# Group-normalised self-attention with residual over 16 images, scores in seven products

A Trainium2 kernel in raw Bass, and a series of changes to it. Each change is traced through the code, then its result is given.

For each of 16 images the kernel normalises the input, forms the scores through seven block products (`PRODUCTS`), takes a softmax with its maximum subtracted, multiplies by the values, and adds the scaled result to the shifted input, in DRAM except where `whole_output` adds it in `xs` for the last image. Most matmul operands are split into a high and a low part, and `three` issues three matmuls per product. The Tensor engine writes the eight PSUM banks of `ring`; the Scalar engine copies products out and makes the high parts, the Vector engine makes the low parts, sums and maxima, and GpSimd does the all-reduces and the accumulating stores. `stage` is reused for the input copy, the blocks and the scores. Semaphores alone order the engines: `s_unit` counts finished Tensor tiles, and semaphores such as `s_p1`, `s_c11` and `s_scaled` announce that a copy, a score tile or a scaled output is done.

## The inputs

The reference program's inputs, by name, type and shape:

~~~text
x: float32 [16, 512, 32, 32]
L0_conv_gn_w: float32 [512]
L0_conv_gn_b: float32 [512]
L0_conv_qkv_w: float32 [1536, 512]
L0_conv_qkv_b: float32 [1536]
L0_conv_out_w: float32 [512, 512]
L0_conv_out_b: float32 [512]
~~~

## The kernel

This version passes the check below. Parts that the changes do not touch are left out, as marked.

~~~python
from contextlib import ExitStack
import numpy as np
import concourse.bass as bass
from concourse import mybir
FP32 = mybir.dt.float32
FP32R = mybir.dt.float32r
ALU = mybir.AluOpType
ACT = mybir.ActivationFunctionType
AX = mybir.AxisListType
P = 128
B, C, H, W = 16, 512, 32, 32
N = H * W
GROUPS = 32
EPS = 1e-5
SCALE = 1.0 / float(C) ** 0.5
CT = C // P
MT = N // P
HALF = 512
NB = N // HALF
DMA = 16
FIRST_T, T_UNITS, S_UNITS, V_UNITS, REST = 8, 14, 28, 8, 44
def unit(b, stage):
    before = 0 if b == 0 else FIRST_T + REST + (b - 1) * (T_UNITS + REST)
    t = FIRST_T if b == 0 else T_UNITS
    return before + {"T": 0, "S": t, "V": t + S_UNITS, "A": t + S_UNITS + V_UNITS}[stage]
T_ORDER = [(0, 1), (1, 1), (2, 1), (3, 1), (0, 0), (1, 0), (2, 0), (3, 0)]
A22, S1, A11, S2, S3, A12, S4 = range(7)
PRODUCTS = [(A11, "b11"), (A12, "b21"), (S1, "t1"), (S2, "t2"), (S3, "t3"), (A22, "t4"), (S4, "b22")]
P_A11, P_A12, P_S1, P_S2, P_S3, P_A22, P_S4 = range(7)
T_PRODUCTS = [P_A11, P_S1, P_S2, P_A12, P_S3, P_A22, P_S4]
T_BANK = {P_A11: 2, P_S2: 2, P_S3: 2, P_A22: 2, P_A12: 0, P_S1: 4, P_S4: 4}
G_PLACE = {A11: 0, A12: 1, S1: 2, S2: 3, S3: 4}
G_TILE = {A22: 8, S4: 9}
T_SUM = {S1: (1, 4), S2: (2, 5), S3: (3, 6), S4: (7, 8)}
T_SPLIT = {A22: 0, A11: 2, A12: 4, S1: 6, S2: 8, S3: 10, S4: 12}
H_SPLIT = ({"t1": 1, "t3": 2, "t2": 3, "t4": 4}, {"t1": 1, "t2": 2, "t3": 3, "t4": 4})
SPLIT_AT = {A11: (1, 2), A22: (3, 5), A12: (4, 6), S1: (7,), S2: (8,), S3: (9,), S4: (10,)}
def splits(b):
    return 0 if b == 0 else 14 + (b - 1) * 10
def split_done(b, a):
    return T_SPLIT[a] + 2 if b == 0 else splits(b) + SPLIT_AT[a][-1]
BQ, BK, BV, GW, GB, BO = (CT * i for i in range(6))
def attention_kernel(nc, x, wq, wk, wv, wo_t, cols, block_avg, out):
# ... lines 44 to 47 left out
    with ctx:
        def sb(name, shape, dt=FP32):
            return ctx.enter_context(nc.sbuf_tensor(name, shape, dt))
        def sem(name):
            return ctx.enter_context(nc.semaphore(name))
# ... lines 53 to 79 left out
        stats_d = nc.dram_tensor("stats_d", (C, NB * 6), FP32).ap()
        pair_d = nc.dram_tensor("pair_d", (C, 2), FP32).ap()
        sum_row, inv_row = (nc.dram_tensor(n, (NB, HALF), FP32).ap() for n in ("sum_row", "inv_row"))
        bias_row = nc.dram_tensor("bias_row", (1, N), FP32).ap()
        g_dram = nc.dram_tensor("g_dram", (2, P, 2, C), FP32).ap()
        ring = ctx.enter_context(nc.psum_tensor("ring", [P, 8, HALF], FP32))
# ... lines 86 to 91 left out
        def h_pair(kb, half):
            at = 4 * kb + half
            return stage[:, at:at + 3:2, :]
# ... lines 95 to 97 left out
        def t_part(t, a, kk, count=1):
            at = 10 + 2 * a + kk
            return t[:, at, :] if count == 1 else t[:, at:at + count, :]
        def t_pair(a):
            return stage[:, t_at[a]:t_at[a] + 2, :]
        def g_rows(t, i):
            return t[:, i // 2:i // 2 + 3:2, i % 2, :]
        def g_block(t_g, t_r, a, kk, o):
            if a in G_PLACE:
                return t_g[:, G_PLACE[a], kk, o * P:(o + 1) * P]
            at = kk * (C // 2) + o * P
            return t_r[:, G_TILE[a], at:at + P]
        g_full = {"a11": stage[:, 4, :], "a12": stage[:, 5, :], "a21": stage[:, 6, :], "a22": stage[:, 7, :],
                  S1: inv[:, :], S2: spare[:, :], S3: all_max[:, :], S4: stage[:, 4, :]}
        def g_place(t_g, t_r, a):
            return t_g[:, G_PLACE[a], :, :].rearrange("p a n -> p (a n)") if a in G_PLACE else t_r[:, G_TILE[a], :]
        def moving(t_h, t_r, name, kk):
            if name[0] == "t":
                return t_r[:, 2 * (int(name[1]) - 1) + kk, :]
            kb, half = int(name[1]) - 1, int(name[2]) - 1
            return t_h[:, 2 * kb + kk, half * HALF:(half + 1) * HALF]
        def v_part(t, m):
            return t[:, 8 + m, :]
        def p_tiles(t, nb, m, count=1):
            at = 16 * nb + m
            return t[:, at:at + count, :]
# ... lines 124 to 141 left out
        s_vec, s_vec_sb = sem("weight_vector_done"), sem("weight_vectors_copied")
        s_unit = sem("unit_done")
        s_stats, s_aggr = sem("stats_done"), sem("channel_stats_done")
        s_affine = sem("affine_step")
# ... lines 146 to 152 left out
        s_dot, s_dotall = sem("key_dot_step"), sem("key_dot_all")
        s_bias_out, s_bias_in, s_kb = sem("key_bias_in_dram"), sem("key_bias_spread"), sem("keybias_done")
        s_a21 = sem("a21_copied")
        s_tsum, s_thi, s_tlo = sem("t_part_summed"), sem("t_part_hi_done"), sem("t_part_lo_done")
        s_tp1, s_tu2, s_tu3, s_ta12 = (sem(f"t_{n}_copied") for n in ("first_product", "second_sum", "third_sum", "a12"))
        s_ta11, s_ta22, s_ta21, s_tsums = sem("t_a11_done"), sem("t_a22_done"), sem("t_a21_done"), sem("t_sums_done")
        s_gsum, s_ghi, s_glo = sem("g_block_summed"), sem("g_sum_hi_done"), sem("g_sum_lo_done")
        s_a22_out, s_s4_out, s_gload = sem("g_a22_in_dram"), sem("g_s4_in_dram"), sem("g_blocks_loaded")
        s_vused = sem("first_v_tiles_used")
        s_p1, s_p2, s_p3 = sem("first_product_copied"), sem("second_sum_copied"), sem("third_sum_copied")
        s_c11, s_c12, s_c21, s_c22 = (sem(f"scores{q}_done") for q in ("11", "12", "21", "22"))
        s_vhi, s_vlo = sem("v_hi_done"), sem("v_lo_done")
        s_rmax = [sem(f"max_step{nb}") for nb in range(NB)]
# ... lines 166 to 168 left out
        s_sum_out, s_sum_in = sem("sums_in_dram"), sem("sums_spread")
        s_own, s_inv_out, s_inv = sem("own_sums_inverted"), sem("inverses_in_dram"), sem("inverses_spread")
        s_shifted = sem("input_shifted")
        s_sent = [sem(f"shifted_input_stored{k}") for k in range(CT)]
        s_scaled = sem("output_scaled")
        s_added = [sem(f"output_added{y}") for y in range(4)]
        s_whole, s_last = sem("last_output_whole"), sem("last_output_stored")
        s_carrier = sem("wait_carrier")
        NORM, GSTEP = 8, 8
        def lone_wait(eng, which, count):
            eng.wait_ge(which, count)
            eng.sem_inc(s_carrier, 1)
        def t_bank_free_at(b, bank):
            if b == 0:
                j = t_bank.index(bank)
                return (s_a21, j + 1) if j < 2 else (s_tsum, (1, 4, 3, 6, 7, 8)[j - 2])
            if bank < 6:
                return (s_ta11, s_ta12, s_ta21)[bank // 2], (b - 1) * 2 + bank % 2 + 1
            return s_scaled, (b - 1) * 8 + bank + 1
        block = ctx.enter_context(nc.Block())
        @block.sync
        def _(sp):
            for k in range(CT):
                for side in range(2):
                    sp.dma_start(raw[0][:, 2 * k + side, :], w_v[0][side][:, k, :]).then_inc(s_w[0][k], DMA)
                if k == 0:
                    sp.dma_start(col[:, :], cols).then_inc(s_col, DMA)
            for k in range(CT):
                sp.dma_start(xs[:, k, :], x_v[0, :, k, :]).then_inc(s_x[k], DMA)
            sp.dma_start(avg[:, :], block_avg).then_inc(s_avg, DMA)
            for k in range(CT):
                for side in range(2):
                    sp.dma_start(raw[1][:, 2 * k + side, :], w_v[1][side][:, k, :]).then_inc(s_w[1][k], DMA)
            def key_bias(b):
                sp.wait_ge(s_dotall, b + 1)
                sp.dma_start(bias_row[:, :], h_full[0:1, 1, :]).then_inc(s_bias_out, DMA)
                sp.wait_ge(s_bias_out, (b + 1) * DMA)
                if b > 0:
                    sp.wait_ge(s_kb, b)
                with nc.allow_non_contiguous_dma(reason="1024 numbers"):
                    sp.dma_start(key_raw[:, :], bias_row[0, :].rearrange("(m p) -> p m", p=P)).then_inc(s_bias_in, DMA)
            def group_stats(n):
# ... lines 211 to 214 left out
                if n > 1:
                    sp.wait_ge(s_scaled, (n - 1) * 8)
                else:
                    sp.wait_ge(s_glo, 1)
                sp.dma_start(of_group[:, :], stats_d.rearrange("(g q) e -> g (q e)", g=GROUPS)).then_inc(s_stats_in, DMA)
# ... lines 220 to 223 left out
            def own_sums(b, nb):
                sp.wait_ge(s_allsum, b * 2 + nb + 1)
                sp.dma_start(sum_row[nb:nb + 1, :], stage[0:1, 8 * nb + 1, :]).then_inc(s_sum_out, DMA)
                sp.wait_ge(s_sum_out, (b * 2 + nb + 1) * DMA)
                sp.dma_start(own_sum[:, :], sum_row[nb, :].rearrange("(p f) -> p f", p=P)).then_inc(s_sum_in, DMA)
            def spread_inverses(b, nb):
# ... lines 230 to 232 left out
                if b + nb > 0:
                    sp.wait_ge(s_scaled, b * 8 + nb * CT)
                else:
                    sp.wait_ge(s_glo, 1)
# ... lines 237 to 269 left out
        def _(pe):
            def three(ps_out, st_hi, st_lo, m_hi, m_lo, first, last, goes_on=False):
                nc.tensor.matmul(ps_out, st_hi, m_hi, start=first, stop=False, skip_group_check=goes_on)
                nc.tensor.matmul(ps_out, st_hi, m_lo, start=False, stop=False, skip_group_check=goes_on)
                return nc.tensor.matmul(ps_out, st_lo, m_hi, start=False, stop=last, skip_group_check=goes_on)
            def weight_vector(v, dst):
                pe.wait_ge(s_rows_sum[v // 2], DMA)
                for i in range(CT):
                    a = nc.tensor.matmul(dst[:, i:i + 1], weighted[v][:, i * P:(i + 1) * P], ones[:, :],
                                         start=True, stop=True)
                a.then_inc(s_vec, 1)
            def product_high(w, k, banks, tiles=range(CT)):
                pe.wait_ge(s_whi[w], k + 1)
                for i in tiles:
                    nc.tensor.matmul(ring[:, banks[i], :], w_hi[w][:, 2 * k, i * P:(i + 1) * P], w_hi[w][:, 2 * k + 1, :],
                                     start=k == 0, stop=False)
# ... lines 286 to 295 left out
            def first_mean():
                pe.wait_ge(s_avg, DMA)
                pe.wait_ge(s_aggr, CT)
                nc.tensor.matmul(ps_mean, avg[:, :], mv[:, :, 0], start=True, stop=True).then_inc(s_mean, 1)
            def first_vectors():
                pe.wait_ge(s_norm, 5)
                pe.wait_ge(s_ones, 1)
                weight_vector(0, ps_kd)
                weight_vector(1, ps_tb)
            def zero_products(count):
                for _ in range(count):
                    nc.tensor.matmul(ring[:, 7, :], zeros[:, 0:P], zeros[:, 0:HALF], start=True, stop=True)
            pe.wait_ge(s_zero, 1)
            zero_products(9)
# ... lines 310 to 323 left out
            product_low(1, 1, u_bank)
            for k in (2, 3):
                product_high(1, k, u_bank)
                product_low(1, k, u_bank)
            def t_bank_free(j):
                if j < 3:
                    pe.wait_ge(s_prod_lo[0], CT)
                elif j < 7:
                    pe.wait_ge(s_prod_lo[1], (1, CT, 2, 3)[j - 3])
                else:
                    pe.wait_ge(s_vec_sb, 3)
            def t_bank_read(b, bank):
                pe.wait_ge(*t_bank_free_at(b, bank))
            def first_t_units():
                def step(j, k):
                    i, half = T_ORDER[j]
                    here, cs = slice(half * HALF, (half + 1) * HALF), slice(i % 2 * P, (i % 2 + 1) * P)
                    block = k // 2 + 2 * (i // 2)
                    return three(ring[:, t_bank[j], :], g_hi[:, block, k % 2, cs], g_lo[:, block, k % 2, cs],
                                 h_hi[:, k, here], h_lo[:, k, here], k == 0, k == CT - 1)
                t_bank_free(0)
                for k in range(CT):
                    pe.wait_ge(s_hlo, k + 1)
                    for j in range(3):
                        a = step(j, k)
                        if k == CT - 1:
                            a.then_inc(s_unit, 1)
                    if k == 0:
                        first_vectors()
                for j in range(3, 8):
                    if j == 6:
                        pe.wait_ge(s_vec_sb, 2)
                        weight_vector(2, ps_ob)
                    t_bank_free(j)
                    for k in range(CT):
                        a = step(j, k)
                    a.then_inc(s_unit, 1)
            def t_products(b):
                for p in T_PRODUCTS:
                    a, name = PRODUCTS[p]
                    opens = p in (P_A11, P_A12, P_S1)
                    if p == P_A11:
                        pe.wait_ge(s_hlo, b * CT + 2)
                    elif p == P_A12:
                        pe.wait_ge(s_hlo, b * CT + 4)
                    elif name[0] == "t":
                        pe.wait_ge(s_hplo, b * 4 + H_SPLIT[1][name])
                    if b == 1 and p == P_S1:
                        pe.wait_ge(s_glo, 4)
                    if p == P_A22:
                        pe.wait_ge(s_gload, (b - 1) * 2 * DMA + 2 * DMA)
                    for o in range(2):
                        if opens:
                            pe.wait_ge(s_scaled, (b - 1) * 8 + T_BANK[p] + o + 1)
                        elif p == P_S2:
                            pe.wait_ge(s_tp1, (b - 1) * 2 + o + 1)
                        elif p == P_S3:
                            pe.wait_ge(s_tu2, (b - 1) * 2 + o + 1)
                        elif p == P_A22:
                            pe.wait_ge(s_tu3, (b - 1) * 2 + o + 1)
                        else:
                            pe.wait_ge(s_ta22, (b - 1) * 2 + o + 1)
                        for kk in range(2):
                            m = three(ring[:, T_BANK[p] + o, :], g_block(g_hi, r_hi, a, kk, o),
                                      g_block(g_lo, r_lo, a, kk, o), moving(h_hi, r_hi, name, kk),
                                      moving(h_lo, r_lo, name, kk), opens and kk == 0, kk == 1, not opens)
                        m.then_inc(s_unit, 1)
            def score_products(b):
                for p, (a, name) in enumerate(PRODUCTS):
                    own_bank = p in (P_A12, P_S1, P_S4)
                    for i in range(CT):
                        cs = slice(i * P, (i + 1) * P)
                        if i == 0:
                            pe.wait_ge(s_tlo, split_done(b, a))
                            if name[0] == "t":
                                pe.wait_ge(s_hplo, b * 4 + H_SPLIT[b > 0][name])
                        if p == P_A11:
                            t_bank_read(b, i)
                        elif p == P_A12:
                            pe.wait_ge(s_p1, b * 4 + i + 1)
                        elif p == P_S1:
                            pe.wait_ge(s_c11, b * 4 + i + 1)
                        elif p == P_S2:
                            pe.wait_ge(s_p1, b * 4 + i + 1)
                        elif p == P_S3:
                            pe.wait_ge(s_p2, b * 4 + i + 1)
                        elif p == P_A22:
                            pe.wait_ge(s_p3, b * 4 + i + 1)
                        else:
                            pe.wait_ge(s_c22, b * 4 + i + 1)
                        at = ring[:, 4 * own_bank + i, :]
                        opens = p in (P_A11, P_S1)
                        for kk in range(2):
                            m = three(at, t_part(r_hi, a, kk)[:, cs], t_part(r_lo, a, kk)[:, cs],
                                      moving(h_hi, r_hi, name, kk), moving(h_lo, r_lo, name, kk),
                                      opens and kk == 0, kk == 1, not opens)
                        m.then_inc(s_unit, 1)
            def v_units(b):
                for m in range(MT):
                    ms = slice(m * P, (m + 1) * P)
                    if m < CT:
                        pe.wait_ge(s_c21, b * 4 + m + 1)
                    else:
                        pe.wait_ge(s_c12, b * 4 + m - CT + 1)
                    if b == 0 and m == 0:
                        pe.wait_ge(s_prod_lo[1], CT)
                    for k in range(CT):
                        a = three(ring[:, m, :], h_hi[:, k, ms], h_lo[:, k, ms], u_hi[:, k, :], u_lo[:, k, :],
                                  k == 0, k == CT - 1)
                    a.then_inc(s_unit, 1)
            def output_units(b, nb):
                by_keys = (b, nb) != (B - 1, NB - 1)
# ... lines 436 to 438 left out
                for c, m in steps:
# ... lines 440 to 442 left out
                    if c == 0:
                        pe.wait_ge(s_vlo, b * 8 + m + 1)
                        pe.wait_ge(s_plo, b * 8 + nb * CT + m // 2 + 1)
                    a = three(ring[:, CT * nb + c, :], v_part(r_hi, m)[:, cs], v_part(r_lo, m)[:, cs],
                              p_tiles(r_hi, nb, m)[:, 0, :], p_tiles(r_lo, nb, m)[:, 0, :], m == 0, m == MT - 1)
                    if m == MT - 1:
                        a.then_inc(s_unit, 1)
                    if nb == 1 and by_keys and m == 1 and c == CT - 1:
                        a.then_inc(s_vused, 1)
# ... lines 452 to 461 left out
        def _(act):
            def weight_part(w, k):
                act.wait_ge(s_w[w][k], 2 * DMA)
                nc.scalar.activation(w_hi[w][:, 2 * k:2 * k + 2, :], raw[w][:, 2 * k:2 * k + 2, :],
                                     ACT.Copy).then_inc(s_whi[w], 1)
            def product_part(w, i, dst, src):
                act.wait_ge(s_prod[w], i + 1)
                nc.scalar.activation(dst, src, ACT.Identity).then_inc(s_prod_hi[w], 1)
            def h_hi_part(k):
                nc.scalar.activation(h_hi[:, k, :], xs[:, k, :], ACT.Identity, bias=h_bias[:, k:k + 1],
                                     scale=h_scale[:, k:k + 1]).then_inc(s_hhi, 1)
            def h_full_part(k, done):
                nc.scalar.activation(h_full[:, k, :], xs[:, k, :], ACT.Identity, bias=h_bias[:, k:k + 1],
                                     scale=h_scale[:, k:k + 1]).then_inc(done, 1)
            def h_combined_part(b, c):
                act.wait_ge(s_hsum, b * 4 + c + 1)
                nc.scalar.activation(r_hi[:, 2 * c:2 * c + 2, :], stage[:, 8 + 2 * c:10 + 2 * c, :],
                                     ACT.Copy).then_inc(s_hphi, 1)
# ... lines 480 to 485 left out
            def first_full(k):
                act.wait_ge(s_rows_sum[0], DMA)
                if k == CT - 1:
                    act.wait_ge(s_vec, 2)
                h_full_part(k, s_first[k])
            def wo_rows_part(k):
                nc.scalar.activation(wo_rows[k][:, :], raw[1][:, 2 * k + 1, :], ACT.Identity,
                                     scale=col[:, BV + k:BV + k + 1]).then_inc(s_rows[1], 1)
# ... lines 494 to 520 left out
            def first_a21(kk):
                act.wait_ge(s_unit, kk + 1)
                if kk == 0:
                    act.wait_ge(s_dot, CT)
                nc.scalar.activation(stage[:, t_full["a21"] + kk, :], ring[:, t_bank[kk], :], ACT.Identity,
                                     bias=t_bias[:, kk:kk + 1]).then_inc(s_a21, 1)
            def first_direct_part(a, kk):
                j = {A22: 2, A11: 4, A12: 6}[a] + kk
                i = T_ORDER[j][0]
                act.wait_ge(s_unit, j + 1)
                nc.scalar.activation(t_part(r_hi, a, kk), ring[:, t_bank[j], :], ACT.Identity,
                                     bias=t_bias[:, i:i + 1]).then_inc(s_thi, 1)
            def first_sum_part(a, kk):
                act.wait_ge(s_tsum, T_SUM[a][kk])
                nc.scalar.activation(t_part(r_hi, a, kk), stage[:, t_full[a] + kk, :], ACT.Copy).then_inc(s_thi, 1)
            def g_sum_part(a, n, count):
                act.wait_ge(s_gsum, count)
                if a == S1:
                    act.wait_ge(s_unit, unit(0, "S"))
                if a == S2:
                    act.wait_ge(s_a22_out, 2 * DMA)
                nc.scalar.activation(g_place(g_hi, r_hi, a), g_full[a], ACT.Copy).then_inc(s_ghi, 1)
            def copy_t(b, p, kk, to, i, done):
                act.wait_ge(s_unit, unit(b, "T") + 2 * T_PRODUCTS.index(p) + kk + 1)
                if kk == 0:
                    if p == P_A11:
                        act.wait_ge(s_dot, (b + 1) * CT)
                    else:
                        act.wait_ge(s_hplo, b * 4 + (2 if p == P_A22 else 1))
                nc.scalar.activation(stage[:, to + kk, :], ring[:, T_BANK[p] + kk, :], ACT.Identity,
                                     bias=t_bias[:, i:i + 1]).then_inc(done, 1)
            def t_block_part(b, a, kk, ready):
                act.wait_ge(ready, (b - 1) * 2 + kk + 1)
                nc.scalar.activation(t_part(r_hi, a, kk), stage[:, t_at[a] + kk, :], ACT.Copy).then_inc(s_thi, 1)
            def t_sum_part(b, a):
                act.wait_ge(s_tsums, (b - 1) * 4 + (S1, S2, S3, S4).index(a) + 1)
                nc.scalar.activation(t_part(r_hi, a, 0, 2), t_pair(a), ACT.Copy).then_inc(s_thi, 1)
            def copy_first(b, i):
                act.wait_ge(*t_bank_free_at(b, CT + i))
                act.wait_ge(s_unit, unit(b, "S") + 4 * P_A11 + i + 1)
                nc.scalar.activation(ring[:, CT + i, :], ring[:, i, :], ACT.Identity).then_inc(s_p1, 1)
            def copy_scores(b, p, i, m, to, done, bank=0):
                act.wait_ge(s_kb, b + 1)
                if b == 0 and p == P_A22:
                    act.wait_ge(s_glo, 4)
                act.wait_ge(s_unit, unit(b, "S") + 4 * p + i + 1)
                nc.scalar.activation(stage[:, to, :], ring[:, bank + i, :], ACT.Identity,
                                     bias=keybias[:, m:m + 1]).then_inc(done, 1)
            def shift_input(b, k):
                if b == 0 and k == 0:
                    act.wait_ge(s_vec_sb, 3)
                nc.scalar.activation(xs[:, k, :], xs[:, k, :], ACT.Identity,
                                     bias=out_bias[:, k:k + 1]).then_inc(s_shifted, 1)
            def group_std_part(n):
                act.wait_ge(s_gstep, (n - 1) * GSTEP + 2)
                nc.scalar.activation(group_std[:, :], group_veps[:, :], ACT.Sqrt).then_inc(s_gstd, 1)
                nc.scalar.activation(exp_scrap[:, :], minus_half[0:GROUPS, 0:1], ACT.Exp).then_inc(s_scrap, 1)
            def exponential(b, nb, q):
                act.wait_ge(s_sub, b * 8 + nb * CT + q + 1)
                here = stage[:, 8 * nb + 2 * q:8 * nb + 2 * q + 2, :]
                nc.scalar.activation(here, here, ACT.Exp, scale=SCALE).then_inc(s_exp, 1)
            def p_part(b, nb, q):
                act.wait_ge(s_exp, b * 8 + nb * CT + q + 1)
                if nb == 0 and q == 0:
                    act.wait_ge(s_unit, unit(b, "V"))
                nc.scalar.activation(p_tiles(r_hi, nb, 2 * q, 2), stage[:, 8 * nb + 2 * q:8 * nb + 2 * q + 2, :],
                                     ACT.Copy).then_inc(s_phi, 1)
            def v_hi_part(b, m):
                if b == 0 and m == 0:
                    act.wait_ge(s_s4_out, 2 * DMA)
                act.wait_ge(s_unit, unit(b, "V") + m + 1)
                nc.scalar.activation(v_part(r_hi, m), ring[:, m, :], ACT.Identity).then_inc(s_vhi, 1)
            for b in range(B):
                if b == 0:
# ... lines 595 to 604 left out
                    for i in range(CT):
                        copy_first(b, i)
                else:
                    for kk in range(2):
                        copy_t(b, P_A11, kk, t_at[A11], kk, s_tp1)
                    for kk in range(2):
                        copy_t(b, P_S2, kk, t_at["a21"], kk, s_tu2)
                    for kk in range(2):
                        t_block_part(b, A11, kk, s_ta11)
                    for kk in range(2):
                        copy_t(b, P_S3, kk, t_at[A22], 2 + kk, s_tu3)
                    for kk in range(2):
                        t_block_part(b, A22, kk, s_ta22)
                        copy_t(b, P_A22, kk, t_at[A12], 2 + kk, s_ta12)
                        t_block_part(b, A12, kk, s_ta12)
                    for i, a in enumerate((S1, S2, S3, S4)):
                        t_sum_part(b, a)
                        copy_first(b, i)
                for k in range(CT):
                    if k == 0:
                        act.wait_ge(s_bias_out, (b + 1) * DMA)
                    copy_scores(b, P_A12, k, k, k, s_c11, CT)
                    shift_input(b, k)
                act.wait_ge(s_tlo, splits(b + 1))
                for i in range(CT):
                    copy_scores(b, P_S2, i, i, 8 + i, s_p2)
                if b == 0:
                    for n, (a, count) in enumerate(((S1, 5), (S2, 6), (S3, 7), (S4, 8))):
                        g_sum_part(a, n, count)
                for i in range(CT):
                    copy_scores(b, P_S3, i, CT + i, 12 + i, s_p3)
                for i in range(CT):
                    copy_scores(b, P_A22, i, CT + i, CT + i, s_c21)
                if b + 1 < B:
                    group_std_part(b + 1)
# ... lines 640 to 662 left out
                if b + 1 < B:
                    act.wait_ge(s_affine, (b + 1) * 3)
                    act.wait_ge(s_unit, unit(b, "A"))
                    for k in range(CT):
                        if k == 0:
# ... lines 668 to 670 left out
                    for c in range(CT):
                        if c == 0:
                            act.wait_ge(s_unit, unit(b, "A") + CT)
                        h_combined_part(b + 1, c)
        @block.gpsimd
        def _(pool):
# ... lines 677 to 679 left out
            def rows(w, k):
                return raw[0][:, 2 * k:2 * k + 2, :] if w == 0 else wo_rows[k][:, :]
# ... lines 682 to 687 left out
            def sum_rows(w):
                pool.wait_ge(s_even[w], DMA)
                pool.wait_ge(s_odd[w], DMA)
                nc.gpsimd.dma_start(rows(w, 3), rows(w, 2), accum_op=ALU.add).then_inc(s_rows_sum[w], DMA)
# ... lines 692 to 698 left out
            def key_dot_all(b):
                lone_wait(pool, s_dot, (b + 1) * CT)
                nc.gpsimd.partition_all_reduce(h_full[:, 1, :], h_full[:, 0, :], P,
                                               bass.bass_isa.ReduceOp.add).then_inc(s_dotall, 1)
# ... lines 703 to 719 left out
            def sum_all(b, nb):
                lone_wait(pool, s_tree, b * 6 + nb * 3 + 3)
                nc.gpsimd.partition_all_reduce(stage[:, 8 * nb + 1, :], stage[:, 8 * nb, :], P,
                                               bass.bass_isa.ReduceOp.add).then_inc(s_allsum, 1)
            def add_output(b, nb, c):
                n = b * 8 + nb * CT + c
                here = slice(nb * HALF, (nb + 1) * HALF)
                if nb == 0:
                    pool.wait_ge(s_sent[c], (b + 1) * DMA)
                pool.wait_ge(s_scaled, n + 1)
                nc.gpsimd.dma_start(out_v[b, :, c, here], scaled[n % 4][:, :],
                                    accum_op=ALU.add).then_inc(s_added[n % 4], DMA)
# ... lines 732 to 750 left out
        def _(dve):
# ... lines 752 to 757 left out
            def weight_rest(w, k):
                dve.wait_ge(s_whi[w], k + 1)
                here = slice(2 * k, 2 * k + 2)
                nc.vector.tensor_tensor(w_lo[w][:, here, :], raw[w][:, here, :], w_hi[w][:, here, :].bitcast(FP32),
                                        ALU.subtract).then_inc(s_wlo[w], 1)
            def product_rest(w, i, dst_lo, dst_hi, src):
                dve.wait_ge(s_prod_hi[w], i + 1)
                nc.vector.tensor_tensor(dst_lo, src, dst_hi.bitcast(FP32), ALU.subtract).then_inc(s_prod_lo[w], 1)
            def g_rest(i):
                product_rest(0, i, g_rows(g_lo, i), g_rows(g_hi, i), ring[:, g_bank[i], :].rearrange("p (a n) -> p a n", a=2))
            def stats_part(n, q):
                k, half = q // NB, q % NB
                if half == 0:
                    dve.wait_ge(s_x[k], (n + 1) * DMA)
                nc.vector.bn_stats(stats[:, k, half, :], xs[:, k, half * HALF:(half + 1) * HALF]).then_inc(s_stats, 1)
            def first_stats_close():
                lone_wait(dve, s_stats, CT * NB)
                for k in range(CT):
                    nc.vector.bn_aggr(mv[:, k, :], stats[:, k, :, :].rearrange("p s e -> p (s e)")).then_inc(s_aggr, 1)
# ... lines 777 to 784 left out
            def first_variance():
                dve.wait_ge(s_var, 1)
                nc.vector.tensor_scalar(veps[:, :], ps_var, EPS, None, ALU.add).then_inc(s_norm, 1)
# ... lines 788 to 817 left out
            def h_combined_rest(n, c):
                dve.wait_ge(s_hphi, n * 4 + c + 1)
                nc.vector.tensor_tensor(r_lo[:, 2 * c:2 * c + 2, :], stage[:, 8 + 2 * c:10 + 2 * c, :],
                                        r_hi[:, 2 * c:2 * c + 2, :].bitcast(FP32), ALU.subtract).then_inc(s_hplo, 1)
# ... lines 822 to 832 left out
            def key_bias(n):
                if n == 0:
                    dve.wait_ge(s_bqk, 1)
                dve.wait_ge(s_bias_in, (n + 1) * DMA)
                nc.vector.tensor_scalar(keybias[:, :], key_raw[:, :], bqk[:, :], None, ALU.add).then_inc(s_kb, 1)
            def first_full(k):
                dve.wait_ge(s_even[0], DMA)
# ... lines 840 to 879 left out
            def first_sum(a, kk):
                j = {S1: 2, S2: 4, S3: 4, S4: 6}[a] + kk
                i = T_ORDER[j][0]
                if a in (S1, S3):
                    dve.wait_ge(s_a21, kk + 1)
                    other = t_full["a21"]
                else:
                    summand = {S2: S1, S4: S2}[a]
                    dve.wait_ge(s_tsum, T_SUM[summand][kk])
                    other = t_full[summand]
                if kk == 0:
# ... lines 891 to 894 left out
                nc.vector.scalar_tensor_tensor(stage[:, t_full[a] + kk, :], ring[:, t_bank[j], :], t_bias[:, i:i + 1],
                                               stage[:, other + kk, :], ALU.add,
                                               ALU.add if a in (S1, S4) else ALU.subtract).then_inc(s_tsum, 1)
            def first_sum_rest(a, kk):
                dve.wait_ge(s_thi, T_SPLIT[a] + kk + 1)
                nc.vector.tensor_tensor(t_part(r_lo, a, kk), stage[:, t_full[a] + kk, :],
                                        t_part(r_hi, a, kk).bitcast(FP32), ALU.subtract).then_inc(s_tlo, 1)
# ... lines 902 to 914 left out
            def g_sum_rest(a, n):
                dve.wait_ge(s_ghi, n + 1)
                nc.vector.tensor_tensor(g_place(g_lo, r_lo, a), g_full[a], g_place(g_hi, r_hi, a).bitcast(FP32),
                                        ALU.subtract).then_inc(s_glo, 1)
            def t_block(b, p, kk, to, copied, done):
                dve.wait_ge(copied, (b - 1) * 2 + kk + 1)
                dve.wait_ge(s_unit, unit(b, "T") + 2 * T_PRODUCTS.index(p) + kk + 1)
                nc.vector.tensor_tensor(stage[:, to + kk, :], stage[:, to + kk, :], ring[:, T_BANK[p] + kk, :],
                                        ALU.add).then_inc(done, 1)
            def t_block_rest(b, a, kk):
                dve.wait_ge(s_thi, splits(b) + SPLIT_AT[a][kk])
                nc.vector.tensor_tensor(t_part(r_lo, a, kk), stage[:, t_at[a] + kk, :],
                                        t_part(r_hi, a, kk).bitcast(FP32), ALU.subtract).then_inc(s_tlo, 1)
            def t_sums(b):
                at = (b - 1) * 4
                dve.wait_ge(s_ta22, b * 2)
                dve.wait_ge(s_ta21, b * 2)
                dve.wait_ge(s_hplo, (b + 1) * 4)
                nc.vector.tensor_tensor(t_pair(S1), t_pair("a21"), t_pair(A22), ALU.add).then_inc(s_tsums, 1)
                dve.wait_ge(s_tsums, at + 1)
                nc.vector.tensor_tensor(t_pair(S2), t_pair(A11), t_pair(S1), ALU.subtract).then_inc(s_tsums, 1)
                nc.vector.tensor_tensor(t_pair(S3), t_pair(A11), t_pair("a21"), ALU.subtract).then_inc(s_tsums, 1)
                dve.wait_ge(s_tsums, at + 2)
                dve.wait_ge(s_tlo, splits(b) + 6)
                nc.vector.tensor_tensor(t_pair(S4), t_pair(A12), t_pair(S2), ALU.add).then_inc(s_tsums, 1)
            def t_sum_rest(b, a):
                dve.wait_ge(s_thi, splits(b) + SPLIT_AT[a][0])
                nc.vector.tensor_tensor(t_part(r_lo, a, 0, 2), t_pair(a), t_part(r_hi, a, 0, 2).bitcast(FP32),
                                        ALU.subtract).then_inc(s_tlo, 1)
            def add_scores(b, p, i, to, copied, done):
                dve.wait_ge(copied, b * 4 + i + 1)
                dve.wait_ge(s_unit, unit(b, "S") + 4 * p + i + 1)
                nc.vector.tensor_tensor(stage[:, to, :], stage[:, to, :], ring[:, CT + i, :], ALU.add).then_inc(done, 1)
            def max_step(b, nb, step, m, ready, count):
                dve.wait_ge(ready, count)
                first = stage[:, (0, 12)[nb], :]
                if step == 1 and b > 0:
                    dve.wait_ge(s_added[nb], b * 2 * DMA)
                if step > 1:
                    dve.wait_ge(s_rmax[nb], b * 7 + step - 1)
                    first = run_max[nb][:, :]
                nc.vector.tensor_tensor(run_max[nb][:, :], first, stage[:, 8 * nb + m, :], ALU.max).then_inc(s_rmax[nb], 1)
# ... lines 957 to 962 left out
            def p_rest(b, nb, q):
                dve.wait_ge(s_phi, b * 8 + nb * CT + q + 1)
                nc.vector.tensor_tensor(p_tiles(r_lo, nb, 2 * q, 2), stage[:, 8 * nb + 2 * q:8 * nb + 2 * q + 2, :],
                                        p_tiles(r_hi, nb, 2 * q, 2).bitcast(FP32), ALU.subtract).then_inc(s_plo, 1)
            def v_rest(b, m):
                dve.wait_ge(s_vhi, b * 8 + m + 1)
                nc.vector.tensor_tensor(v_part(r_lo, m), ring[:, m, :], v_part(r_hi, m).bitcast(FP32),
                                        ALU.subtract).then_inc(s_vlo, 1)
            def sum_tree(b, nb):
# ... lines 972 to 980 left out
            def inverse(b, nb):
                dve.wait_ge(s_sum_in, (b * 2 + nb + 1) * DMA)
                if b + nb > 0:
                    dve.wait_ge(s_inv_out, (b * 2 + nb) * DMA)
                nc.vector.reciprocal(own_inv[:, :], own_sum[:, :]).then_inc(s_own, 1)
            def scale_output(b, nb, c):
                n = b * 8 + nb * CT + c
                dve.wait_ge(s_inv, (b * 2 + nb + 1) * DMA)
                dve.wait_ge(s_unit, unit(b, "A") + nb * CT + c + 1)
                if b == B - 1 and nb == 1:
                    dve.wait_ge(s_whole, c + 1)
                elif n >= 4:
                    dve.wait_ge(s_added[n % 4], n // 4 * DMA)
                nc.vector.tensor_tensor(scaled[n % 4][:, :], ring[:, CT * nb + c, :], inv[:, :],
                                        ALU.mult).then_inc(s_scaled, 1)
            def whole_output(nb, c):
                n = (B - 1) * 8 + nb * CT + c
                here = slice(nb * HALF, (nb + 1) * HALF)
                dve.wait_ge(s_shifted, B * CT)
                dve.wait_ge(s_scaled, n + 1)
                nc.vector.tensor_tensor(xs[:, c, here], xs[:, c, here], scaled[n % 4][:, :],
                                        ALU.add).then_inc(s_whole, 1)
# ... lines 1003 to 1021 left out
            def group_spread(n):
                channels = [GROUPS, C // GROUPS]
                nc.vector.tensor_copy(group_pair[:, :, 0], group_mv[:, 0:1].to_broadcast(channels)).then_inc(s_gstep, 1)
                dve.wait_ge(s_gstep, (n - 1) * GSTEP + 6)
                nc.vector.tensor_copy(group_pair[:, :, 1], group_rstd[:, 0:1].to_broadcast(channels)).then_inc(s_gstep, 1)
# ... lines 1027 to 1034 left out
            for b in range(B):
                more = b + 1 < B
                if b == 0:
# ... lines 1038 to 1047 left out
                        for a in (S1, S2, S3):
                            first_sum(a, kk)
                    for kk in range(2):
                        first_direct_rest(A12, kk)
                    h_combined_rest(0, 1)
                    for kk in range(2):
                        first_sum(S4, kk)
                    for a in (S1, S2):
                        for kk in range(2):
                            first_sum_rest(a, kk)
                    key_bias(b)
                    for i in range(CT):
                        if i > 0:
                            max_step(b, 0, i, i, s_c11, b * 4 + i + 1)
                    for kk in range(2):
                        first_sum_rest(S3, kk)
                    h_combined_rest(0, 3)
                    for kk in range(2):
                        first_sum_rest(S4, kk)
                    g_sums()
                else:
                    for kk in range(2):
                        t_block(b, P_A12, kk, t_at[A11], s_tp1, s_ta11)
                    for kk in range(2):
                        t_block_rest(b, A11, kk)
                    for kk in range(2):
                        t_block(b, P_S1, kk, t_at[A22], s_tu3, s_ta22)
                    for kk in range(2):
                        t_block_rest(b, A22, kk)
                        t_block_rest(b, A12, kk)
                    for kk in range(2):
                        t_block(b, P_S4, kk, t_at["a21"], s_tu2, s_ta21)
                    t_sums(b)
                    t_sum_rest(b, S1)
                    key_bias(b)
                    t_sum_rest(b, S2)
                    for i in range(1, CT):
                        max_step(b, 0, i, i, s_c11, b * 4 + i + 1)
                    t_sum_rest(b, S3)
                    t_sum_rest(b, S4)
                if more:
                    for q in range(CT * NB):
                        stats_part(b + 1, q)
                if b == 0:
                    for n, a in enumerate((S1, S2, S3, S4)):
                        g_sum_rest(a, n)
                for i in range(CT):
                    add_scores(b, P_S1, i, 12 + i, s_p3, s_c22)
                    if i > 0:
                        max_step(b, 1, i, CT + i, s_c22, b * 4 + i + 1)
# ... lines 1098 to 1147 left out
def kernel(x, L0_conv_gn_w, L0_conv_gn_b, L0_conv_qkv_w, L0_conv_qkv_b, L0_conv_out_w, L0_conv_out_b):
# ... lines 1149 to 1162 left out
    ins = [nc.dram_tensor(n, a.shape, mybir.dt.from_np(a.dtype), kind="ExternalInput").ap() for n, a in arrays.items()]
    out = nc.dram_tensor("out", (B, C, N), FP32, kind="ExternalOutput").ap()
# ... lines 1165 to 1168 left out
~~~

## The check

Each version is built for the chip and then run in the instruction-level simulator with its race detector on. The run must end, and the outputs must be finite and agree with the reference within bounds. A version can fail by a data race (a PSUM bank conflict among them), a semaphore race, a deadlock, NaN or inf, wrong values, a read of memory that it has not written, or a refusal by the build. The simulator fills memory that was never written with NaN and refuses most reads of bytes that still belong to an earlier tile.

## Change 1, to the kernel above

~~~diff
--- before.py
+++ after.py
@@ -412,7 +412,7 @@
                         else:
                             pe.wait_ge(s_c22, b * 4 + i + 1)
                         at = ring[:, 4 * own_bank + i, :]
-                        opens = p in (P_A11, P_S1)
+                        opens = p in (P_A11, P_A12, P_S1)
                         for kk in range(2):
                             m = three(at, t_part(r_hi, a, kk)[:, cs], t_part(r_lo, a, kk)[:, cs],
                                       moving(h_hi, r_hi, name, kk), moving(h_lo, r_lo, name, kk),
~~~

The change adds `P_A12` to the products for which `opens` is true in `score_products`, which sets the start flag on its first matmul and clears `skip_group_check`. Two things are to be checked: whether `ring[:, CT + i, :]` holds both the `P_A11` and `P_A12` products when `copy_scores` reads it, and whether the `kk == 1` matmuls of `P_A12` add to those of `kk == 0`.

`copy_first` writes the `P_A11` product from `ring[:, i, :]` into `ring[:, CT + i, :]` and increments `s_p1`. `P_A12` tile `i` waits `pe.wait_ge(s_p1, b * 4 + i + 1)`, so the copy has landed before its first matmul. `own_bank` puts that matmul on bank `4 + i`, the copy's own bank. With `opens` true, `three` issues it with `start=True`. The Trainium skill's page "PSUM — Partial Sum Buffer" says that the first matmul of a group clears the bank's written bits and overwrites the data it writes. All 512 columns of the copied product are therefore replaced. `copy_scores` then reads the `P_A12` product alone, adds `keybias`, and stores it in `stage[:, k, :]` for `k` from 0 to 3.

The second place holds. Only the first of a tile's six matmuls gets the flag, because `opens and kk == 0` is false at `kk == 1` and `three` passes `first` to its first call only. The `kk == 1` matmuls add to set bits. Still, the four `s_c11` score tiles of every image lack the `P_A11` term, so the softmax and the output are wrong.

Verdict: it gives wrong values.

Result: the version gave wrong values.

~~~text
output 0 (16, 512, 32, 32): relative error 7.575e-02 (under 2e-2 is asked for); farthest at (12, 336, 4, 21): 1.7893931865692139 for 3.8478379249572754
~~~

## Change 2, to the kernel above

~~~diff
--- before.py
+++ after.py
@@ -564,7 +564,7 @@
                 if b == 0 and p == P_A22:
                     act.wait_ge(s_glo, 4)
                 act.wait_ge(s_unit, unit(b, "S") + 4 * p + i + 1)
-                nc.scalar.activation(stage[:, to, :], ring[:, bank + i, :], ACT.Identity,
+                nc.scalar.activation(stage[:, to, :], ring[:, i, :], ACT.Identity,
                                      bias=keybias[:, m:m + 1]).then_inc(done, 1)
             def shift_input(b, k):
                 if b == 0 and k == 0:
@@ -623,7 +623,7 @@
                 for k in range(CT):
                     if k == 0:
                         act.wait_ge(s_bias_out, (b + 1) * DMA)
-                    copy_scores(b, P_A12, k, k, k, s_c11, CT)
+                    copy_scores(b, P_A12, CT + k, k, k, s_c11)
                     shift_input(b, k)
                 act.wait_ge(s_tlo, splits(b + 1))
                 for i in range(CT):
~~~

The change makes `copy_scores` read `ring[:, i, :]` without `bank`, and passes `CT + k` as `i` in the `P_A12` call. Two things are to be checked: whether the `s_unit` count awaited in that call can be reached before the `s_c11` increment that `P_S1` awaits, and whether `ring[:, i, :]` is the bank holding the scores meant for each call.

In image 0, `unit(0, "S")` is 8, the eight tiles of `first_t_units`. `P_A11` brings `s_unit` to 12 and the four tiles of `P_A12`, product index 1, bring it to 16. The call for `k = 0` now passes `i = CT + 0 = 4`, so `copy_scores` waits for 8 + 4·1 + 4 + 1 = 17. Increment 17 belongs to tile 0 of `P_S1`, the next product on the Tensor engine. Before its matmuls that tile must pass `pe.wait_ge(s_c11, b * 4 + i + 1)`, which asks for 1. `s_c11` is still 0, because its first increment is attached to the activation that waits for 17. The Scalar engine needs a `P_S1` tile, and the Tensor engine needs the Scalar copy. By the Trainium skill's page "TensorE: Matmul & The Clock Gate" the Scalar queue is strict FIFO, so nothing behind the copy can break the circle.

The bank choice is right: `CT + k` names banks 4 to 7 for `P_A12`, and the other calls already used `bank` 0. The index also enters the `s_unit` count, and there the kernel stops.

Verdict: it deadlocks.

Result: the version deadlocked.

~~~text
DeadlockException: Deadlock detected!
simulate(): machine quiescent with 43 timeline(s) still parked — deadlock:
  core 0 I-11442: parked on SemWait { wait: SyncWait { sync_type: semaphore, id: 144, ant_name: Some("unit_done"), wait_mode: sem_ge_imm, wait_value: Some(17), wait_reg: None }, receive_overhead_ns: 8 }
  core 0 I-11444: parked on DeviceAcquire { device: Engine { engine: Activation, component: WAIT_STAGE }, role: OTHER, parts: DeviceParts { mask: 65535, mode: 0 } }
  core 0 I-11446: parked on DeviceAcquire { device: Engine { engine: Activation, component: WAIT_STAGE }, role: OTHER, parts: DeviceParts { mask: 65535, mode: 0 } }
  core 0 I-1168: parked on DeviceAcquire { device: Engine { engine: PE, component: WAIT_STAGE }, role: OTHER, parts: DeviceParts { mask: 65535, mode: 0 } }
[cut]
~~~

## Change 3, to the kernel above

~~~diff
--- before.py
+++ after.py
@@ -564,7 +564,7 @@
                 if b == 0 and p == P_A22:
                     act.wait_ge(s_glo, 4)
                 act.wait_ge(s_unit, unit(b, "S") + 4 * p + i + 1)
-                nc.scalar.activation(stage[:, to, :], ring[:, bank + i, :], ACT.Identity,
+                nc.scalar.activation(stage[:, to, :], ring[:, i, :], ACT.Identity,
                                      bias=keybias[:, m:m + 1]).then_inc(done, 1)
             def shift_input(b, k):
                 if b == 0 and k == 0:
~~~

The change makes `copy_scores` read `ring[:, i, :]` in place of `ring[:, bank + i, :]`, leaving the `bank` parameter and all callers as they are. Two things are to be checked: whether the bank read in the `P_A12` call holds the complete sum for `s_c11`, and whether that read is ordered against the `P_S2` matmuls that write banks 0 to 3 after `s_p1`.

The caller still passes `copy_scores(b, P_A12, k, k, k, s_c11, CT)`, but the body no longer uses `bank`, so the call reads `ring[:, k, :]`, banks 0 to 3. Those banks were opened by `P_A11`, and `copy_first` only reads them. `P_A12` has `own_bank` true and adds its product to the copy in banks 4 to 7. The full sum of `P_A11` and `P_A12` therefore stands in bank `4 + k`, while bank `k` holds the `P_A11` product alone. That partial score goes to `stage[:, k, :]` with `keybias`, and `s_c11` announces it. `P_S1` then opens bank `4 + k` and overwrites the sum unread.

The read is ordered all the same. `P_S2` waits `s_p1`, which `copy_first` raised earlier, but `P_S1` stands before it and waits for `s_c11` up to `b * 4 + 4`. The Trainium skill's page "TensorE: Matmul & The Clock Gate" has matmuls start and complete in program order, so all four reads finish before `P_S2` begins. There is no race: four score tiles per image lack the `P_A12` term, and the output is wrong.

Verdict: it gives wrong values.

Result: the version gave wrong values.

~~~text
output 0 (16, 512, 32, 32): relative error 7.552e-02 (under 2e-2 is asked for); farthest at (4, 212, 5, 11): -1.693299412727356 for -3.7579455375671387
~~~
